# A change to a kernel

A Trainium2 kernel in raw Bass. Each change is traced through the code before it is run; then its result is given, and at the end why.

## The inputs

From the reference program:

~~~python
kernel_name = 'mk_adj_preln_d2_adj_256_6af9d3'
~~~

The reference program's inputs, by name, type and shape:

~~~text
x: float32 [128, 128, 256]
adj: float32 [128, 128, 128]
L0_gnn_weight: float32 [256, 256]
L0_gnn_bias: float32 [256]
L1_gnn_fc_w: float32 [256, 2048]
L1_gnn_fc_b: float32 [2048]
L1_gnn_q_w: float32 [256, 1]
L1_gnn_q_b: float32 [1]
L1_gnn_k_w: float32 [256, 1]
L1_gnn_k_b: float32 [1]
L1_gnn_fp_w: float32 [2048, 256]
L1_gnn_fp_b: float32 [256]
~~~

## The kernel

This version passes the check below. Parts that the changes do not touch are left out, as marked.

~~~python
from contextlib import ExitStack
import concourse.bass as bass
from concourse import mybir
F32 = mybir.dt.float32
F32R = mybir.dt.float32r
ALU = mybir.AluOpType
ACT = mybir.ActivationFunctionType
P = 128
D = 256
DT = D // P
H = 8
J = 2
NEG = 1.0e9
SLOPE = 0.01
EPS = 1e-5
BANK = 512
HC = 4
NC = H // HC
CH = HC * P
KEYS = J * H
ROWS = 2 * H
KQ = 32
WIDE = D + ROWS
PITCH = D + 64
LINE = 64
SPAN = 256
U = 3
RSIZE = 4
WARM = 10
PIECES = ((0, 1), (1, 2), (2, 3), (3, 4), (4, 6), (6, 8))
STARTS = [h for h, _ in PIECES]
A0, A1, A2, B0, B1, B2, SIXTH = range(7)
HERE, THERE = 7, 8
PARTS = 9
LAST = (HERE, THERE)
TERMS = 6
RING = ((B0, -1), (A1, 0), (A2, 0), (THERE, 1), (A0, 0), (B1, 0), (SIXTH, 0), (B2, 0))
TRING = ((3, -1), (0, 0), (1, 0), (2, 0))
BEFORE = ((A0, A1), (A2, SIXTH, HERE)), ((B0, B1), (B2, SIXTH, THERE))
def gnn_pair(nc, graph, identity, head_mask, row_coef, w0, bias0, fc_wT, fc_b, qk_w, q_b, k_b, fp_w, fp_b, out):
    NP = graph.shape[0]
    assert NP == 64
    def has(p):
        return not isinstance(p, int) or 0 <= p < NP
    def is_last(p):
        return isinstance(p, int) and p == NP - 1
    with ExitStack() as ctx:
        def sb(name, shape, dt=F32, align=32):
            return ctx.enter_context(nc.sbuf_tensor(name, shape, dt, align_bytes=align))
        def psum(name, shape):
            return ctx.enter_context(nc.psum_tensor(name, shape, F32))
        def sem(name):
            return ctx.enter_context(nc.semaphore(name))
        def two(name, shape, dt=F32, align=32):
            return [sb(f"{name}{k}", shape, dt, align) for k in range(J)]
        def three(name, shape, dt=F32, align=32):
            return [sb(f"{name}{k}", shape, dt, align) for k in range(U)]
        def three_small(name):
            small = sb(name, [P, U, J])
            return [small[:, k, :] for k in range(U)]
        def sems(name, n):
            return [sem(f"{name}{k}") for k in range(n)]
        ah_hi, ah_lo = three("ah_hi", [P, J, DT, P], F32R, SPAN), three("ah_lo", [P, J, DT, P], F32R, SPAN)
        hT_hi, hT_lo = three("hT_hi", [P, DT, J, P], F32R, SPAN), three("hT_lo", [P, DT, J, P], F32R, SPAN)
        pT_hi, pT_lo = two("pT_hi", [P, H, P], F32R, SPAN), two("pT_lo", [P, H, P], F32R, SPAN)
        fcb = sb("fcb", [P, H * DT], F32, SPAN)
# ... lines 67 to 70 left out
        ident = sb("ident", [P, P], F32, LINE)
        n_hi, n_lo = sb("n_hi", [P, DT, PITCH], F32R, LINE), sb("n_lo", [P, DT, PITCH], F32R, LINE)
        b0_row = sb("b0_row", [P, D])
        qk = sb("qk", [P, DT, 2])
# ... lines 75 to 95 left out
        key_rows = [nc.dram_tensor(f"key_rows{k}", [J * H, P], F32).ap() for k in range(U)]
# ... lines 97 to 114 left out
        h1T = bank1[:].rearrange("p (t j n) -> p t j n", j=J, t=DT)
        here = bank1
        turned = bank1[0:J * H, 3 * P:4 * P]
        ybank_jd = ybank[:].rearrange("p (j d) -> p j d", j=J)
# ... lines 119 to 134 left out
        pe_turn, v_rows = sem("pe_turn"), sem("v_rows")
        pe_g, a_g, v_g = sems("pe_g", PARTS), sems("a_g", PARTS), sems("v_g", PARTS)
        g_keys, v_mx, v_leaky = sems("g_keys", J * NC), sems("v_mx", J * NC), sems("v_leaky", J * NC)
        a_exp, v_rinv, g_norm = sems("a_exp", J * NC), sems("v_rinv", J * NC), sems("g_norm", J * NC)
# ... lines 139 to 141 left out
        def x_of(q):
            return g_in[q][:, 0:J * D].rearrange("p (j d) -> p j d", j=J)
        def adj_of(q):
            return g_in[q][:, J * D:J * D + J * P].rearrange("p (j n) -> p j n", j=J)
        def adjT_of(q):
            return g_in[q][:, J * D + J * P:].rearrange("p (j n) -> p j n", j=J)
        def m_at(m, n, dt, h):
            return m[:, dt, h * D:(h + 1) * D] if h < H - 1 else n[:, dt, 0:D]
        def u_at(n, dt, h):
            return n[:, dt, D:WIDE].rearrange("p (k h) -> p h k", k=2)[:, h, :]
        def g_at(g, last, q, j, h):
            return g[:, j, h * D:(h + 1) * D] if h < H - 1 else last[q][:, j, :]
        def piece(g, n):
            if n == SIXTH:
                return g[:, :, 6 * D:7 * D]
            return g[:, n // 3, n % 3 * BANK:(n % 3 + 1) * BANK]
        def bank_of(n, p):
            bank = gbank[tenant(RING, RSIZE, n, p)[0]]
            return bank[:].rearrange("p (j d) -> p j d", j=J) if n == SIXTH else bank[:]
        def last_bank(j, p):
            return here if j == 0 else gbank[tenant(RING, RSIZE, THERE, p)[0]]
        def steady(eng, step, first, last):
            with eng.Fori(first, last - U + 1, U) as i:
                for k in range(U):
                    step(i + k, (first + k) % U)
        def tenant(ring, size, key, p):
            n = [k for k, s in ring].index(key)
            at = n
            while True:
                at -= size
                back, m = -(at // len(ring)), at % len(ring)
                pair = p - back + ring[m][1] - ring[n][1]
                if has(pair) or (isinstance(pair, int) and pair + len(ring) < 0):
                    break
            return n % size, ring[m][0], pair
        @block.sync
        def _(sp):
            def weights_in(c):
                t = slice(DT * PIECES[c][0], DT * PIECES[c][1])
                at = slice(t.start % H, t.start % H + t.stop - t.start)
                sp.dma_start(fcT_sb[t.start // H][:, at, :], fc_wT[:, t, :]).then_inc(s_weights[c], 16)
            def weights_out(c):
                t = slice(DT * PIECES[c][0], DT * PIECES[c][1])
                at = slice(t.start % H, t.start % H + t.stop - t.start)
                sp.dma_start(fp_sb[t.start // H][:, at, 0:D], fp_w[:, t, :]).then_inc(s_weights[c], 16)
            def load_w0():
                sp.dma_start(w0_f, w0).then_inc(s_w0, 16)
            def load_bias0():
                sp.dma_start(b0_row[:], bias0.partition_broadcast(P)).then_inc(s_b0, 16)
            def load_identity():
                sp.dma_start(ident[:], identity).then_inc(s_ident, 16)
            def load_key_bias():
                sp.dma_start(kqb[:, 0:1], k_b.partition_broadcast(P)).then_inc(s_kqb, 16)
            def load_query_bias():
                sp.dma_start(kqb[:, 1:2], q_b.partition_broadcast(P)).then_inc(s_kqb, 16)
            def load_output_bias():
                sp.dma_start(c_row[:], fp_b.partition_broadcast(P)).then_inc(s_crow, 16)
            def load(p, q):
                if has(p - U):
                    sp.wait_ge(a_h0f, 2 * (p - U + 1))
                    sp.wait_ge(pe_ah, p - U + 1)
                    sp.wait_ge(g_xb, p - U + 1)
                    sp.wait_ge(g_t, p - U + 1)
                if has(p - 1):
                    sp.wait_ge(s_loaded, 16 * (p + 1) - 16)
                sp.dma_start(g_in[q][:], graph[p]).then_inc(s_loaded, 16)
            def store(p):
                sp.wait_ge(g_res, p + 1)
                sp.dma_start(out[p].rearrange("n (j d) -> n j d", j=J), res).then_inc(s_stored, 16)
            def keys_out(p, q):
                sp.wait_ge(v_rows, p + 1)
                sp.dma_start(key_rows[q], rows[:]).then_inc(s_rows, 16)
            def keys_in(p, q, j):
                sp.wait_ge(s_rows, 16 * (p + 1))
                if has(p - 1):
                    sp.wait_ge(s_keys[j], 16 * p)
                if not has(p - 1):
                    sp.wait_ge(v_m, H * DT)
                if isinstance(p, int) and p == U - 1:
                    sp.wait_ge(v_cpart, H)
                sp.dma_start(keys[q][:, j, :, :].rearrange("p h n -> p (h n)"),
                             key_rows[q][j * H:(j + 1) * H, :].rearrange("r n -> (r n)").partition_broadcast(P))\
                  .then_inc(s_keys[j], 16)
            def store_graph(p, j):
                sp.wait_ge(g_res, p + 1 + j)
                sp.dma_start(out[p][:, j * D:(j + 1) * D], res[:, j, :]).then_inc(s_stored, 16)
# ... lines 228 to 274 left out
            def step(i, q):
                load(i + 3, q)
                keys_in(i - 1, (q + 2) % U, 0)
                keys_in(i - 1, (q + 2) % U, 1)
                store(i - 3)
                keys_out(i, q)
# ... lines 281 to 300 left out
                store(61)
                store(62)
                store_graph(63, 0)
                store_graph(63, 1)
            begin()
            steady(sp, step, 6, 60)
            finish()
            sp.wait_ge(s_stored, 16 * (NP + 1))
        @block.tensor
        def _(pe):
            def split(out_ap, pairs, first=True, last=True, part=slice(None)):
                terms = [(w, m) for (wh, wl), (mh, ml) in pairs for w, m in ((wl, mh), (wh, ml), (wh, mh))]
                for n, (w, m) in list(enumerate(terms))[part]:
                    mm = pe.matmul(out_ap, w, m, start=first and n == 0, stop=last and n == len(terms) - 1)
                return mm
            def warm():
                pe.wait_ge(g_ones, 1)
                for n in range(WARM):
                    pe.matmul(tbank[:, 0:P], ones[:], ones[:], start=True, stop=True)
            def fold(n):
                h, dt = n // DT, n % DT
                if dt == 0 and h in STARTS:
                    pe.wait_ge(s_weights[STARTS.index(h)], 32)
                if n == 0:
                    pe.wait_ge(g_qk, 2)
                if n >= RSIZE:
                    pe.wait_ge(v_m, n - RSIZE + 1)
                for kt in range(DT):
                    t = h * DT + kt
                    mm = pe.matmul(gbank[n % RSIZE][:, 0:D + 2], fcT_sb[t // H][:, t % H, dt * P:(dt + 1) * P],
                                   fp_sb[t // H][:, t % H, :], start=kt == 0, stop=kt == DT - 1)
                mm.then_inc(pe_m, 1)
            def key_query_bias():
                pe.wait_ge(v_bias, 4)
                pe.matmul(ybank[:, 0:ROWS], ones[:], b_rows[:], start=True, stop=True).then_inc(pe_bias, 1)
            def output_bias():
                pe.wait_ge(v_kqbias, 1)
                pe.wait_ge(v_cpart, H * DT)
                pe.matmul(ybank[:, 0:D], ones[:], c_part, start=True, stop=True).then_inc(pe_crow, 1)
            def ring_free(n, p):
                bank, m, pair = tenant(RING, RSIZE, n, p)
                if has(pair):
                    pe.wait_ge(v_g[m], pair + 1)
                return gbank[bank]
            def aggregate(p, q):
                pe.wait_ge(a_h0f, 2 * (p + 1))
                if has(p - 1):
                    pe.wait_ge(v_x1, p)
                for j in range(J):
                    for dt in range(DT):
                        mm = pe.matmul(sums[:, j, dt, :], h0_f[q][:, j, dt * P:(dt + 1) * P], adjT_of(q)[:, j, :],
                                       start=True, stop=True)
                mm.then_inc(pe_ah, 1)
            def turn_keys(p, q):
                for j in range(J):
                    pe.wait_ge(v_kq[j], p + 1)
                pe.wait_ge(v_g[HERE], p + 1)
                pe.transpose(turned, kq_sb[q][:, 0, :, :].rearrange("p j h -> p (j h)"), ident[:]).then_inc(pe_turn, 1)
            def transform(p, q):
                pe.wait_ge(v_ah, p + 1)
                if not has(p - 1):
                    pe.wait_ge(v_w0lo, 1)
                for j in range(J):
                    mm = split(out0[:, j, :],
                               [((ah_hi[q][:, j, dt, :], ah_lo[q][:, j, dt, :]), (w0_hi[:, dt, :], w0_lo[:, dt, :]))
                                for dt in range(DT)])
                mm.then_inc(pe_out0, 1)
            def transpose_h(p, q):
                pe.wait_ge(a_h1, 2 * (p + 1))
                if has(p - 1):
                    pe.wait_ge(v_g[HERE], p)
                    pe.wait_ge(v_rows, p)
                    pe.wait_ge(v_hTlo, p)
                else:
                    pe.wait_ge(s_ident, 16)
                for j in range(J):
                    for dt in range(DT):
                        mm = pe.transpose(h1T[:, dt, j, :], h1[q][:, j, dt * P:(dt + 1) * P], ident[:])
                mm.then_inc(pe_zT, 1)
            def h_ready(p):
                pe.wait_ge(v_hTlo, p + 1)
            def folded(p):
                if not has(p - 1):
                    pe.wait_ge(v_m, H * DT)
                    pe.wait_ge(v_ulo, H * DT)
            def last_head(p, q, j):
                bank = here if j == 0 else ring_free(THERE, p)
                folded(p)
                split(bank[:, 0:WIDE],
                      [((hT_hi[q][:, dt, j, :], hT_lo[q][:, dt, j, :]), (n_hi[:, dt, 0:WIDE], n_lo[:, dt, 0:WIDE]))
                       for dt in range(DT)]).then_inc(pe_g[LAST[j]], 1)
            def piece_terms(q, n, out_ap, part):
                j, s = n // 3, slice(n % 3 * BANK, (n % 3 + 1) * BANK)
                return split(out_ap,
                             [((hT_hi[q][:, dt, j, :], hT_lo[q][:, dt, j, :]), (m_hi[:, dt, s], m_lo[:, dt, s]))
                              for dt in range(DT)], part=part)
            def project(p, q, n):
                bank = ring_free(n, p)
                folded(p)
                piece_terms(q, n, bank[:], slice(None)).then_inc(pe_g[n], 1)
            def project_part(p, q, n, first, stop):
                bank = ring_free(n, p)
                folded(p)
                mm = piece_terms(q, n, bank[:], slice(first, stop))
                if stop == TERMS:
                    mm.then_inc(pe_g[n], 1)
            def sixth_heads(p, q):
                bank = ring_free(SIXTH, p)
                folded(p)
                s = slice(6 * D, 7 * D)
                for j in range(J):
                    mm = split(bank[:, j * D:(j + 1) * D],
                               [((hT_hi[q][:, dt, j, :], hT_lo[q][:, dt, j, :]), (m_hi[:, dt, s], m_lo[:, dt, s]))
                                for dt in range(DT)])
                mm.then_inc(pe_g[SIXTH], 1)
            def transpose_p(p, j, c):
                pe.wait_ge(g_norm[NC * j + c], p + 1)
                m, pair = tenant(TRING, 1, NC * j + c, p)[1:]
                if has(pair):
                    pe.wait_ge(v_pT[m], pair + 1)
                for h in range(HC):
                    mm = pe.transpose(tbank[:, h * P:(h + 1) * P], att[j][c][:, h * P:(h + 1) * P], ident[:])
                mm.then_inc(pe_pT[NC * j + c], 1)
            def attend(p, q, j, c):
                pe.wait_ge(v_pT[NC * j + c], p + 1)
                for n in BEFORE[j][c]:
                    pe.wait_ge(v_g[n], p + 1)
                if j == 0 and c == 0 and has(p - 1):
                    pe.wait_ge(v_y, p)
                elif j == 0 and c == 0:
                    pe.wait_ge(v_crow, 1)
                if j == 1 and c == 0 and is_last(p):
                    pe.wait_ge(v_x1, p + 1)
                mm = split(y_last[j] if is_last(p) else ybank_jd[:, j, :],
                           [((pT_hi[j][:, h, :], pT_lo[j][:, h, :]),
                             (g_at(g_hi, last_hi, q, j, h), g_at(g_lo, last_lo, q, j, h)))
                            for h in range(c * HC, (c + 1) * HC)], first=c == 0, last=c == NC - 1)
                if c == NC - 1 and (j == J - 1 or is_last(p)):
                    mm.then_inc(pe_y, 1)
            def begin():
                warm()
                key_query_bias()
                fold(0)
                fold(1)
                fold(2)
                aggregate(0, 0)
                fold(3)
                fold(4)
                fold(5)
                transform(0, 0)
                fold(6)
                fold(7)
                fold(8)
                fold(9)
                fold(10)
                fold(11)
                aggregate(1, 1)
                fold(12)
                fold(13)
                fold(14)
                fold(15)
                transpose_h(0, 0)
                transform(1, 1)
                h_ready(0)
                last_head(0, 0, 0)
                last_head(0, 0, 1)
                aggregate(2, 2)
                turn_keys(0, 0)
                project(0, 0, A1)
                transform(2, 2)
                transpose_h(1, 1)
                project(0, 0, A2)
                h_ready(1)
                last_head(1, 1, 0)
                last_head(1, 1, 1)
                project(0, 0, A0)
                turn_keys(1, 1)
                project(0, 0, B1)
                sixth_heads(0, 0)
                aggregate(3, 0)
                transpose_h(2, 2)
                output_bias()
                project(0, 0, B2)
                project(0, 0, B0)
                transpose_p(0, 0, 0)
                transform(3, 0)
                attend(0, 0, 0, 0)
                transpose_p(0, 0, 1)
                h_ready(2)
                last_head(2, 2, 0)
                project(1, 1, A1)
                attend(0, 0, 0, 1)
                transpose_p(0, 1, 0)
                project(1, 1, A2)
                last_head(2, 2, 1)
                transpose_p(0, 1, 1)
                attend(0, 0, 1, 0)
                project(1, 1, A0)
                transpose_p(1, 0, 0)
                attend(0, 0, 1, 1)
                turn_keys(2, 2)
                project(1, 1, B1)
                transpose_p(1, 0, 1)
                sixth_heads(1, 1)
                project(1, 1, B2)
                attend(1, 1, 0, 0)
                transpose_p(1, 1, 0)
                project(1, 1, B0)
                attend(1, 1, 0, 1)
                project(2, 2, A1)
                project(2, 2, A2)
                aggregate(4, 1)
                transpose_p(1, 1, 1)
                transpose_h(3, 0)
                attend(1, 1, 1, 0)
                h_ready(3)
                last_head(3, 0, 0)
                last_head(3, 0, 1)
                project(2, 2, A0)
                attend(1, 1, 1, 1)
                turn_keys(3, 0)
                project(2, 2, B1)
                transpose_p(2, 0, 0)
                transform(4, 1)
                sixth_heads(2, 2)
                project(2, 2, B2)
                transpose_p(2, 0, 1)
                project(2, 2, B0)
                attend(2, 2, 0, 0)
                transpose_p(2, 1, 0)
                attend(2, 2, 0, 1)
                project(3, 0, A1)
                transpose_p(2, 1, 1)
                transpose_h(4, 1)
                project(3, 0, A2)
                attend(2, 2, 1, 0)
                h_ready(4)
                last_head(4, 1, 0)
                last_head(4, 1, 1)
                project(3, 0, A0)
                attend(2, 2, 1, 1)
                turn_keys(4, 1)
                transpose_p(3, 0, 0)
                project(3, 0, B1)
                aggregate(5, 2)
                sixth_heads(3, 0)
                project(3, 0, B2)
                transpose_p(3, 0, 1)
                transform(5, 2)
                project_part(3, 0, B0, 0, 3)
                attend(3, 0, 0, 0)
                transpose_p(3, 1, 0)
                aggregate(6, 0)
            def step(i, q):
                project_part(i - 1, (q + 2) % U, B0, 3, 6)
                project_part(i, q, A1, 0, 1)
                attend(i - 1, (q + 2) % U, 0, 1)
                transpose_h(i + 1, (q + 1) % U)
                project_part(i, q, A1, 1, 6)
                transpose_p(i - 1, 1, 1)
                project(i, q, A2)
                h_ready(i + 1)
                last_head(i + 1, (q + 1) % U, 0)
                last_head(i + 1, (q + 1) % U, 1)
                project(i, q, A0)
                project_part(i, q, B1, 0, 1)
                attend(i - 1, (q + 2) % U, 1, 0)
                attend(i - 1, (q + 2) % U, 1, 1)
                turn_keys(i + 1, (q + 1) % U)
                transpose_p(i, 0, 0)
                project_part(i, q, B1, 1, 6)
                project_part(i, q, B2, 0, 2)
                sixth_heads(i, q)
                transform(i + 2, (q + 2) % U)
                transpose_p(i, 0, 1)
                project_part(i, q, B2, 2, 6)
                project_part(i, q, B0, 0, 3)
                attend(i, q, 0, 0)
                aggregate(i + 3, q)
                transpose_p(i, 1, 0)
            def finish():
                project_part(60, 0, B0, 3, 6)
                project_part(61, 1, A1, 0, 1)
                attend(60, 0, 0, 1)
                transpose_h(62, 2)
                project_part(61, 1, A1, 1, 6)
                transpose_p(60, 1, 1)
                project(61, 1, A2)
                h_ready(62)
                last_head(62, 2, 0)
                last_head(62, 2, 1)
                project(61, 1, A0)
                project_part(61, 1, B1, 0, 1)
                attend(60, 0, 1, 0)
                attend(60, 0, 1, 1)
                turn_keys(62, 2)
                transpose_p(61, 0, 0)
                project_part(61, 1, B1, 1, 6)
                project_part(61, 1, B2, 0, 2)
                sixth_heads(61, 1)
                transform(63, 0)
                transpose_p(61, 0, 1)
                project_part(61, 1, B2, 2, 6)
                project_part(61, 1, B0, 0, 3)
                attend(61, 1, 0, 0)
                transpose_p(61, 1, 0)
                project_part(61, 1, B0, 3, 6)
                project_part(62, 2, A1, 0, 1)
                attend(61, 1, 0, 1)
                transpose_h(63, 0)
                project_part(62, 2, A1, 1, 6)
                transpose_p(61, 1, 1)
                project(62, 2, A2)
                h_ready(63)
                last_head(63, 0, 0)
                last_head(63, 0, 1)
                project(62, 2, A0)
                project_part(62, 2, B1, 0, 1)
                attend(61, 1, 1, 0)
                attend(61, 1, 1, 1)
                turn_keys(63, 0)
                transpose_p(62, 0, 0)
                project_part(62, 2, B1, 1, 6)
                project_part(62, 2, B2, 0, 2)
                sixth_heads(62, 2)
                transpose_p(62, 0, 1)
                project_part(62, 2, B2, 2, 6)
                project_part(62, 2, B0, 0, 3)
                attend(62, 2, 0, 0)
                transpose_p(62, 1, 0)
                project_part(62, 2, B0, 3, 6)
                project_part(63, 0, A1, 0, 1)
                attend(62, 2, 0, 1)
                project_part(63, 0, A1, 1, 6)
                transpose_p(62, 1, 1)
                project(63, 0, A2)
                project(63, 0, A0)
                project_part(63, 0, B1, 0, 1)
                attend(62, 2, 1, 0)
                attend(62, 2, 1, 1)
                transpose_p(63, 0, 0)
                project_part(63, 0, B1, 1, 6)
                project_part(63, 0, B2, 0, 2)
                sixth_heads(63, 0)
                transpose_p(63, 0, 1)
                project_part(63, 0, B2, 2, 6)
                project_part(63, 0, B0, 0, 3)
                attend(63, 0, 0, 0)
                transpose_p(63, 1, 0)
                project_part(63, 0, B0, 3, 6)
                attend(63, 0, 0, 1)
                transpose_p(63, 1, 1)
                attend(63, 0, 1, 0)
                attend(63, 0, 1, 1)
            begin()
            steady(pe, step, 4, 61)
            finish()
        @block.vector
        def _(dve):
            def fold_low(n):
                h, dt = n // DT, n % DT
                dve.wait_ge(a_m, n + 1)
                dve.wait_ge(a_uhi, n + 1)
                dve.scalar_tensor_tensor(out=u_at(n_lo, dt, h), in0=gbank[n % RSIZE][:, D:D + 2], scalar=-1.0,
                                         in1=u_at(n_hi, dt, h).bitcast(F32), op0=ALU.mult, op1=ALU.subtract)\
                   .then_inc(v_ulo, 1)
                dve.tensor_tensor(m_at(m_lo, n_lo, dt, h), gbank[n % RSIZE][:, 0:D],
                                  m_at(m_hi, n_hi, dt, h).bitcast(F32), ALU.subtract).then_inc(v_m, 1)
            def bias_part(t):
                if t % DT == 0 and t // DT in STARTS:
                    dve.wait_ge(s_weights[STARTS.index(t // DT)], 32)
                if t == 0:
                    dve.wait_ge(s_small, 32)
                    dve.tensor_scalar(c_part, fp_sb[t // H][:, t % H, 0:D], fcb[:, t:t + 1], None, ALU.mult).then_inc(v_cpart, 1)
                else:
                    dve.wait_ge(v_cpart, t)
                    dve.scalar_tensor_tensor(out=c_part, in0=fp_sb[t // H][:, t % H, 0:D], scalar=fcb[:, t:t + 1], in1=c_part,
                                             op0=ALU.mult, op1=ALU.add).then_inc(v_cpart, 1)
            def bias_rows():
                dve.wait_ge(s_small, 32)
                for kt in range(DT):
                    b = fcb[:].rearrange("p (h t) -> p h t", t=DT)[:, :, kt]
                    dve.tensor_tensor(b_part[:, kt, :, :], b.unsqueeze(2).broadcast_to([P, H, 2]),
                                      qk[:, kt, :].unsqueeze(1).broadcast_to([P, H, 2]), ALU.mult).then_inc(v_bias, 1)
                dve.wait_ge(v_bias, 2)
                dve.tensor_tensor(b_sum[:], b_part[:, 0, :, :], b_part[:, 1, :, :], ALU.add).then_inc(v_bias, 1)
                dve.wait_ge(v_bias, 3)
                dve.tensor_copy(b_rows[:].rearrange("p (k h) -> p k h", k=2), b_sum[:].rearrange("p h k -> p k h"))\
                   .then_inc(v_bias, 1)
            def key_query_bias():
                dve.wait_ge(s_kqb, 32)
                dve.wait_ge(pe_bias, 1)
                dve.scalar_tensor_tensor(out=kq_bias[:].rearrange("p (k h) -> p k h", k=2),
                                         in0=ybank[:, 0:ROWS].rearrange("p (k h) -> p k h", k=2), scalar=-1.0,
                                         in1=kqb[:].unsqueeze(2).broadcast_to([P, 2, H]), op0=ALU.mult,
                                         op1=ALU.subtract).then_inc(v_kqbias, 1)
            def w0_low():
                dve.wait_ge(a_w0hi, 1)
                dve.tensor_tensor(w0_lo[:], w0_f, w0_hi[:].bitcast(F32), ALU.subtract).then_inc(v_w0lo, 1)
            def output_row():
                dve.wait_ge(pe_crow, 1)
                dve.wait_ge(s_crow, 16)
                dve.tensor_tensor(c_row[:], c_row[:], ybank[:, 0:D], ALU.add).then_inc(v_crow, 1)
            def stats0(p, q):
                dve.wait_ge(s_loaded, 16 * (p + 1))
                for j in range(J):
                    dve.bn_stats(st0[q][:, j, :], x_of(q)[:, j, :]).then_inc(v_st0, 1)
            def mean0(p, q):
                dve.wait_ge(v_st0, 2 * (p + 1))
                dve.memset(gate[:, q:q + 1], 0.0)
                for j in range(J):
                    dve.bn_aggr(mv0[q][:, j, :], st0[q][:, j, :]).then_inc(v_mv0, 1)
            def ah_rest(p, q):
                dve.wait_ge(a_ahhi, p + 1)
                dve.tensor_tensor(ah_lo[q][:], sums[:], ah_hi[q][:].bitcast(F32), ALU.subtract).then_inc(v_ah, 1)
            def residual0(p, q):
                dve.wait_ge(pe_out0, p + 1)
                dve.wait_ge(g_xb, p + 1)
                if has(p - U):
                    dve.wait_ge(g_res, p - U + 1)
                dve.tensor_tensor(x1[q][:], out0, xb[q][:], ALU.add).then_inc(v_x1, 1)
            def stats1(p, q):
                dve.wait_ge(v_x1, p + 1)
                for j in range(J):
                    dve.bn_stats(st1[q][:, j, :], x1[q][:, j, :]).then_inc(v_st1, 1)
            def mean1(p, q):
                dve.wait_ge(v_st1, 2 * (p + 1))
                dve.memset(gate[:, U + q:U + q + 1], 0.0)
                for j in range(J):
                    dve.bn_aggr(mv1[q][:, j, :], st1[q][:, j, :]).then_inc(v_mv1, 1)
            def hT_low(p, q):
                dve.wait_ge(a_hThi, p + 1)
                dve.tensor_tensor(hT_lo[q][:], h1T[:], hT_hi[q][:].bitcast(F32), ALU.subtract)\
                   .then_inc(v_hTlo, 1)
            def keys_queries(p, q, j):
                dve.wait_ge(a_g[LAST[j]], p + 1)
                if not has(p - 1):
                    dve.wait_ge(v_kqbias, 1)
                dve.tensor_tensor(kq_sb[q][:, :, j, :], last_bank(j, p)[:, D:WIDE].rearrange("p (k h) -> p k h", k=2),
                                  kq_bias[:].rearrange("p (k h) -> p k h", k=2), ALU.add).then_inc(v_kq[j], 1)
            def key_rows_out(p):
                dve.wait_ge(pe_turn, p + 1)
                if has(p - 1):
                    dve.wait_ge(s_rows, 16 * p)
                dve.tensor_copy(rows[:], turned).then_inc(v_rows, 1)
            def last_low(p, q, j):
                dve.wait_ge(a_g[LAST[j]], p + 1)
                dve.tensor_tensor(last_lo[q][:, j, :], last_bank(j, p)[:, 0:D], last_hi[q][:, j, :].bitcast(F32),
                                  ALU.subtract).then_inc(v_g[LAST[j]], 1)
            def g_low(p, n):
                dve.wait_ge(a_g[n], p + 1)
                dve.tensor_tensor(piece(g_lo, n), bank_of(n, p), piece(g_hi, n).bitcast(F32), ALU.subtract)\
                   .then_inc(v_g[n], 1)
            def pT_low(p, j, c):
                dve.wait_ge(a_pT[NC * j + c], p + 1)
                hs = slice(c * HC, (c + 1) * HC)
                rows = tbank[:].rearrange("p (h n) -> p h n", h=HC)
                dve.tensor_tensor(pT_lo[j][:, hs, :], rows, pT_hi[j][:, hs, :].bitcast(F32), ALU.subtract)\
                   .then_inc(v_pT[NC * j + c], 1)
            def mask_min(p, q, j, c):
                a = att[j][c]
                dve.wait_ge(g_keys[NC * j + c], p + 1)
                dve.wait_ge(v_kq[j], p + 1)
                for h in range(HC):
                    s = slice(h * P, (h + 1) * P)
                    r = dve.tensor_scalar(a[:, s], a[:, s], kq_sb[q][:, 1, j, c * HC + h:c * HC + h + 1], None, ALU.add,
                                          ALU.min, accum_out=a[:, CH + h:CH + h + 1])
                r.then_inc(v_mx[NC * j + c], 1)
            def leaky(p, j, c):
                a = att[j][c]
                dve.wait_ge(v_mx[NC * j + c], p + 1)
                dve.scalar_tensor_tensor(out=a, in0=a, scalar=SLOPE, in1=a, op0=ALU.mult, op1=ALU.min)\
                   .then_inc(v_leaky[NC * j + c], 1)
            def inverse(p, j, c):
                dve.wait_ge(a_exp[NC * j + c], p + 1)
                dve.reciprocal(rinv[j][c][:], esum[j][c][:]).then_inc(v_rinv[NC * j + c], 1)
            def add_feats(p, q):
                dve.wait_ge(pe_y, p + 1)
                dve.wait_ge(g_feats, p + 1)
                if has(p - 1):
                    dve.wait_ge(a_th, p)
                else:
                    dve.wait_ge(v_cpart, H * DT)
                dve.tensor_tensor(y, ybank_jd[:], feats_b[q][:], ALU.add).then_inc(v_y, 1)
            def add_feats_graph(p, q, j):
                dve.wait_ge(pe_y, p + 1 + j)
                dve.wait_ge(g_feats, p + 1)
                dve.wait_ge(a_th, p)
                dve.tensor_tensor(y[:, j, :], y_last[j], feats_b[q][:, j, :], ALU.add).then_inc(v_y, 1)
            def begin():
# ... lines 791 to 860 left out
                key_rows_out(1)
                g_low(0, A0)
                mask_min(0, 0, 0, 0)
                mask_min(0, 0, 0, 1)
# ... lines 865 to 901 left out
                add_feats(0, 0)
                g_low(1, A0)
                inverse(1, 1, 0)
                mask_min(1, 1, 1, 1)
# ... lines 906 to 913 left out
                mean1(3, 0)
                g_low(1, B0)
                g_low(1, B2)
                pT_low(1, 1, 0)
                mask_min(2, 2, 0, 1)
                mask_min(2, 2, 0, 0)
                leaky(2, 0, 0)
                hT_low(3, 0)
                pT_low(1, 1, 1)
                leaky(2, 0, 1)
                mask_min(2, 2, 1, 0)
                mask_min(2, 2, 1, 1)
                inverse(2, 0, 0)
                keys_queries(3, 0, 0)
                keys_queries(3, 0, 1)
                last_low(3, 0, 0)
                g_low(2, A1)
                ah_rest(4, 1)
                leaky(2, 1, 1)
                inverse(2, 0, 1)
                add_feats(1, 1)
                key_rows_out(3)
                leaky(2, 1, 0)
                g_low(2, A2)
                last_low(3, 0, 1)
                pT_low(2, 0, 0)
                g_low(2, A0)
                mean0(5, 2)
                residual0(4, 1)
                inverse(2, 1, 0)
                stats1(4, 1)
                inverse(2, 1, 1)
                stats0(6, 0)
                mean1(4, 1)
                mean0(6, 0)
                pT_low(2, 0, 1)
                g_low(2, SIXTH)
                g_low(2, B1)
                g_low(2, B0)
                g_low(2, B2)
                pT_low(2, 1, 0)
                mask_min(3, 0, 0, 0)
                leaky(3, 0, 0)
                hT_low(4, 1)
                g_low(3, A1)
                mask_min(3, 0, 0, 1)
                pT_low(2, 1, 1)
                g_low(3, A2)
                inverse(3, 0, 0)
                leaky(3, 0, 1)
                keys_queries(4, 1, 0)
                keys_queries(4, 1, 1)
                last_low(4, 1, 0)
                last_low(4, 1, 1)
                key_rows_out(4)
                mask_min(3, 0, 1, 0)
                add_feats(2, 2)
                inverse(3, 0, 1)
                leaky(3, 1, 0)
                pT_low(3, 0, 0)
                mask_min(3, 0, 1, 1)
                ah_rest(5, 2)
                leaky(3, 1, 1)
                g_low(3, A0)
                inverse(3, 1, 0)
                pT_low(3, 0, 1)
                residual0(5, 2)
                stats1(5, 2)
                g_low(3, B1)
                mean1(5, 2)
            def step(i, q):
                stats0(i + 3, q)
                g_low(i - 1, SIXTH)
                mean0(i + 3, q)
                inverse(i - 1, 1, 1)
                pT_low(i - 1, 1, 0)
                mask_min(i, q, 0, 0)
                g_low(i - 1, B0)
                g_low(i - 1, B2)
                leaky(i, 0, 0)
                hT_low(i + 1, (q + 1) % U)
                mask_min(i, q, 0, 1)
                mask_min(i, q, 1, 1)
                g_low(i, A1)
                pT_low(i - 1, 1, 1)
                keys_queries(i + 1, (q + 1) % U, 0)
                last_low(i + 1, (q + 1) % U, 0)
                inverse(i, 0, 0)
                leaky(i, 0, 1)
                keys_queries(i + 1, (q + 1) % U, 1)
                last_low(i + 1, (q + 1) % U, 1)
                mask_min(i, q, 1, 0)
                inverse(i, 0, 1)
                g_low(i, A2)
                ah_rest(i + 2, (q + 2) % U)
                add_feats(i - 1, (q + 2) % U)
                key_rows_out(i + 1)
                leaky(i, 1, 0)
                leaky(i, 1, 1)
                pT_low(i, 0, 0)
                g_low(i, A0)
                residual0(i + 2, (q + 2) % U)
                inverse(i, 1, 0)
                stats1(i + 2, (q + 2) % U)
                mean1(i + 2, (q + 2) % U)
                pT_low(i, 0, 1)
                g_low(i, B1)
            def finish():
                g_low(60, SIXTH)
                inverse(60, 1, 1)
                pT_low(60, 1, 0)
                mask_min(61, 1, 0, 0)
                g_low(60, B0)
                g_low(60, B2)
                leaky(61, 0, 0)
                hT_low(62, 2)
                mask_min(61, 1, 0, 1)
                mask_min(61, 1, 1, 1)
                g_low(61, A1)
                pT_low(60, 1, 1)
                keys_queries(62, 2, 0)
                last_low(62, 2, 0)
                inverse(61, 0, 0)
                leaky(61, 0, 1)
                keys_queries(62, 2, 1)
                last_low(62, 2, 1)
                mask_min(61, 1, 1, 0)
                inverse(61, 0, 1)
                g_low(61, A2)
                ah_rest(63, 0)
                add_feats(60, 0)
                key_rows_out(62)
                leaky(61, 1, 0)
                leaky(61, 1, 1)
                pT_low(61, 0, 0)
                g_low(61, A0)
                residual0(63, 0)
                inverse(61, 1, 0)
                stats1(63, 0)
                mean1(63, 0)
                pT_low(61, 0, 1)
                g_low(61, B1)
                g_low(61, SIXTH)
                inverse(61, 1, 1)
                pT_low(61, 1, 0)
                mask_min(62, 2, 0, 0)
                g_low(61, B0)
                g_low(61, B2)
                leaky(62, 0, 0)
                hT_low(63, 0)
                mask_min(62, 2, 0, 1)
                mask_min(62, 2, 1, 1)
                g_low(62, A1)
                pT_low(61, 1, 1)
                keys_queries(63, 0, 0)
                last_low(63, 0, 0)
                inverse(62, 0, 0)
                leaky(62, 0, 1)
                keys_queries(63, 0, 1)
                last_low(63, 0, 1)
                mask_min(62, 2, 1, 0)
                inverse(62, 0, 1)
                g_low(62, A2)
                add_feats(61, 1)
                key_rows_out(63)
                leaky(62, 1, 0)
                leaky(62, 1, 1)
                pT_low(62, 0, 0)
                g_low(62, A0)
                inverse(62, 1, 0)
                pT_low(62, 0, 1)
                g_low(62, B1)
                g_low(62, SIXTH)
                inverse(62, 1, 1)
# ... lines 1088 to 1104 left out
                pT_low(63, 0, 0)
                g_low(63, A0)
                inverse(63, 1, 0)
                pT_low(63, 0, 1)
# ... lines 1109 to 1121 left out
        def _(act):
            def fold_high(n):
                h, dt = n // DT, n % DT
                act.wait_ge(pe_m, n + 1)
                act.activation(m_at(m_hi, n_hi, dt, h), gbank[n % RSIZE][:, 0:D], ACT.Copy).then_inc(a_m, 1)
                act.activation(u_at(n_hi, dt, h), gbank[n % RSIZE][:, D:D + 2], ACT.Copy, scale=-1.0).then_inc(a_uhi, 1)
            def load_key_query():
                act.dma_start(qk[:], qk_w).then_inc(s_small, 16)
            def load_bias():
                act.dma_start(fcb[:], fc_b).then_inc(s_small, 16)
            def w0_high():
                act.wait_ge(s_w0, 16)
                act.activation(w0_hi[:], w0_f, ACT.Copy).then_inc(a_w0hi, 1)
            def h0_relu(p, q):
                act.wait_ge(g_nmr0, p + 1)
                if has(p - U):
                    act.wait_ge(pe_ah, p - U + 1)
                for j in range(J):
                    act.activation(h0_f[q][:, j, :], x_of(q)[:, j, :], ACT.Relu, scale=rs0[q][:, j:j + 1],
                                   bias=nmr0[q][:, j:j + 1]).then_inc(a_h0f, 1)
            def ah_high(p, q):
                act.wait_ge(pe_ah, p + 1)
                act.activation(ah_hi[q][:], sums[:], ACT.Copy).then_inc(a_ahhi, 1)
            def h1_relu(p, q):
                act.wait_ge(g_nmr1, p + 1)
                for j in range(J):
                    act.activation(h1[q][:, j, :], x1[q][:, j, :], ACT.Relu, scale=rs1[q][:, j:j + 1],
                                   bias=nmr1[q][:, j:j + 1]).then_inc(a_h1, 1)
            def hT_high(p, q):
                act.wait_ge(pe_zT, p + 1)
                act.activation(hT_hi[q][:], h1T[:], ACT.Copy).then_inc(a_hThi, 1)
            def last_high(p, q, j):
                act.wait_ge(pe_g[LAST[j]], p + 1)
                act.activation(last_hi[q][:, j, :], last_bank(j, p)[:, 0:D], ACT.Copy).then_inc(a_g[LAST[j]], 1)
            def g_high(p, n):
                act.wait_ge(pe_g[n], p + 1)
                act.activation(piece(g_hi, n), bank_of(n, p), ACT.Copy).then_inc(a_g[n], 1)
            def exp(p, j, c):
                a = att[j][c]
                act.wait_ge(v_leaky[NC * j + c], p + 1)
                for h in range(HC):
                    s = slice(h * P, (h + 1) * P)
                    e = act.activation(a[:, s], a[:, s], ACT.Exp, scale=-1.0, bias=a[:, CH + h:CH + h + 1],
                                       accum_out=esum[j][c][:, h:h + 1])
                e.then_inc(a_exp[NC * j + c], 1)
            def pT_high(p, j, c):
                act.wait_ge(pe_pT[NC * j + c], p + 1)
                rows = tbank[:].rearrange("p (h n) -> p h n", h=HC)
                act.activation(pT_hi[j][:, c * HC:(c + 1) * HC, :], rows, ACT.Copy).then_inc(a_pT[NC * j + c], 1)
            def tanh(p):
                act.wait_ge(v_y, p + 1)
                if has(p - 1):
                    act.wait_ge(a_sg, p)
                act.activation(th, y, ACT.Tanh, scale=0.5).then_inc(a_th, 1)
            def sigmoid(p):
                act.wait_ge(a_th, p + 1)
                if has(p - 1):
                    act.wait_ge(g_res, p)
                act.activation(sg, th, ACT.Copy, scale=0.5, bias=0.5).then_inc(a_sg, 1)
            def tanh_graph(p, j):
                act.wait_ge(v_y, p + 1 + j)
                act.wait_ge(a_sg, p)
                act.activation(th[:, j, :], y[:, j, :], ACT.Tanh, scale=0.5).then_inc(a_th, 1)
            def sigmoid_graph(p, j):
                act.wait_ge(a_th, p + 1 + j)
                act.wait_ge(g_res, p)
                act.activation(sg[:, j, :], th[:, j, :], ACT.Copy, scale=0.5, bias=0.5).then_inc(a_sg, 1)
            def begin():
# ... lines 1190 to 1224 left out
                last_high(1, 1, 1)
                g_high(0, A0)
                h1_relu(2, 2)
                g_high(0, SIXTH)
# ... lines 1229 to 1248 left out
                last_high(2, 2, 1)
                g_high(1, A0)
                exp(1, 1, 0)
                g_high(1, SIXTH)
# ... lines 1253 to 1270 left out
                tanh(1)
                g_high(2, A0)
                sigmoid(1)
                pT_high(2, 0, 0)
# ... lines 1275 to 1290 left out
                last_high(4, 1, 1)
                g_high(3, A0)
                exp(3, 0, 1)
                tanh(2)
# ... lines 1295 to 1310 left out
            def step(i, q):
# ... lines 1312 to 1316 left out
                exp(i, 0, 1)
                g_high(i, A0)
                pT_high(i, 0, 0)
                tanh(i - 1)
# ... lines 1321 to 1334 left out
            def finish():
# ... lines 1336 to 1340 left out
                exp(61, 0, 1)
                g_high(61, A0)
                pT_high(61, 0, 0)
                tanh(60)
# ... lines 1345 to 1361 left out
                exp(62, 0, 1)
                g_high(62, A0)
                pT_high(62, 0, 0)
                tanh(61)
# ... lines 1366 to 1378 left out
                exp(63, 0, 1)
                g_high(63, A0)
                pT_high(63, 0, 0)
                tanh(62)
# ... lines 1383 to 1401 left out
            def fill():
                gp.memset(ones[:], 1.0).then_inc(g_ones, 1)
                gp.memset(neg_half[:], -0.5)
                gp.memset(zero[:], 0.0)
                gp.memset(eps[:], EPS).then_inc(g_fill, 1)
                gp.wait_ge(g_fill, 1)
            def weight_columns():
                gp.wait_ge(s_small, 32)
                for w in fp_sb:
                    gp.tensor_copy(w[:, :, D:D + 2].rearrange("p (h t) k -> p h t k", t=DT),
                                   qk[:].unsqueeze(1).broadcast_to([P, H // 2, DT, 2])).then_inc(g_qk, 1)
            def variance0(p, q):
                gp.wait_ge(v_mv0, 2 * (p + 1))
                gp.tensor_tensor(ve0[q][:], mv0[q][:, :, 1], eps[:].broadcast_to([P, J]), ALU.add).then_inc(g_ve0, 1)
            def minus_mean0(p, q):
                gp.wait_ge(v_mv0, 2 * (p + 1))
                gp.tensor_tensor(nm0[q][:], zero[:].broadcast_to([P, J]), mv0[q][:, :, 0], ALU.subtract)\
                  .then_inc(g_nm0, 1)
            def rstd0(p, q):
                gp.wait_ge(g_ve0, p + 1)
                gp.tensor_tensor(rs0[q][:], ve0[q][:], neg_half[:].broadcast_to([P, J]), ALU.pow).then_inc(g_rs0, 1)
            def shift0(p, q):
                gp.wait_ge(g_rs0, p + 1)
                gp.wait_ge(g_nm0, p + 1)
                gp.tensor_tensor(nmr0[q][:], nm0[q][:], rs0[q][:], ALU.mult).then_inc(g_nmr0, 1)
            def variance1(p, q):
                gp.wait_ge(v_mv1, 2 * (p + 1))
                gp.tensor_tensor(ve1[q][:], mv1[q][:, :, 1], eps[:].broadcast_to([P, J]), ALU.add).then_inc(g_ve1, 1)
            def minus_mean1(p, q):
                gp.wait_ge(v_mv1, 2 * (p + 1))
                gp.tensor_tensor(nm1[q][:], zero[:].broadcast_to([P, J]), mv1[q][:, :, 0], ALU.subtract)\
                  .then_inc(g_nm1, 1)
            def rstd1(p, q):
                gp.wait_ge(g_ve1, p + 1)
                gp.tensor_tensor(rs1[q][:], ve1[q][:], neg_half[:].broadcast_to([P, J]), ALU.pow).then_inc(g_rs1, 1)
            def shift1(p, q):
                gp.wait_ge(g_rs1, p + 1)
                gp.wait_ge(g_nm1, p + 1)
                gp.tensor_tensor(nmr1[q][:], nm1[q][:], rs1[q][:], ALU.mult).then_inc(g_nmr1, 1)
# ... lines 1441 to 1451 left out
            def mask_keys(p, q, j, c):
                gp.wait_ge(s_keys[j], 16 * (p + 1))
                gp.wait_ge(g_t, p + 1)
                if has(p - 1):
                    gp.wait_ge(pe_pT[NC * j + c], p)
                a = att[j][c][:, 0:CH].rearrange("p (h n) -> p h n", h=HC)
                gp.tensor_tensor(a, keys[q][:, j, c * HC:(c + 1) * HC, :],
                                 t_pos[q][:, j, :].unsqueeze(1).broadcast_to([P, HC, P]), ALU.add)\
                  .then_inc(g_keys[NC * j + c], 1)
            def normalise(p, j, c):
                gp.wait_ge(v_rinv[NC * j + c], p + 1)
                a = att[j][c][:, 0:CH].rearrange("p (h n) -> p h n", h=HC)
                gp.tensor_tensor(a, a, rinv[j][c][:].unsqueeze(2).broadcast_to([P, HC, P]), ALU.mult)\
                  .then_inc(g_norm[NC * j + c], 1)
            def feats(p, q):
                gp.wait_ge(a_h1, 2 * (p + 1))
                if not has(p - 1):
                    gp.wait_ge(v_crow, 1)
                if has(p - U):
                    gp.wait_ge(v_y, p - U + 1)
                gp.tensor_tensor(feats_b[q][:], h1[q][:], c_row[:].unsqueeze(1).broadcast_to([P, J, D]), ALU.add)\
                  .then_inc(g_feats, 1)
            def residual1(p, q):
                gp.wait_ge(a_sg, p + 1)
                if has(p - 1):
                    gp.wait_ge(s_stored, 16 * p)
                gp.tensor_tensor(res, sg, x1[q][:], ALU.add).then_inc(g_res, 1)
            def residual1_graph(p, q, j):
                gp.wait_ge(a_sg, p + 1 + j)
                gp.wait_ge(s_stored, 16 * p)
                gp.tensor_tensor(res[:, j, :], sg[:, j, :], x1[q][:, j, :], ALU.add).then_inc(g_res, 1)
# ... lines 1483 to 1700 left out
def kernel(x, adj, L0_gnn_weight, L0_gnn_bias, L1_gnn_fc_w, L1_gnn_fc_b, L1_gnn_q_w, L1_gnn_q_b,
# ... lines 1702 to 1705 left out
    B = x.shape[0]
    NP = B // J
    x, adj = np.asarray(x), np.asarray(adj)
    def by_pair(a):
        return a.reshape(NP, J, P, -1).transpose(0, 2, 1, 3).reshape(NP, P, -1)
    def by_tile(a):
        a = np.asarray(a)
        return np.ascontiguousarray(a.reshape(-1, P, a.shape[-1]).transpose(1, 0, 2))
    graph = np.ascontiguousarray(np.concatenate(
        [by_pair(x), by_pair(adj), by_pair(adj.transpose(0, 2, 1))], axis=2))
    row = np.arange(P)
    j, kind, part = row // KQ, row % KQ // (2 * H), row % (2 * H) // H
    used = j < J
    head_mask = ((row[:, None] % H == np.arange(H)[None, :]) & used[:, None])
    head_mask = np.ascontiguousarray(np.repeat(head_mask[:, :, None], P, axis=2).astype(np.float32))
    key, query = used & (kind == 0), used & (kind == 1)
    coef = np.stack([key, query, -1.0 * (used & (part == 1)), key, query,
                     query & (j == 0), query & (j == 1), key & (j == 0), key & (j == 1), 0 * row],
                    axis=1).astype(np.float32)
# ... lines 1725 to 1740 left out
    args = [nc.dram_tensor(f"{name}_dram", a.shape, F32, kind="ExternalInput").ap() for name, a in arrays.items()]
    out = nc.dram_tensor("out_dram", (NP, P, J * D), F32, kind="ExternalOutput").ap()
    gnn_pair(nc, *args, out)
    got = run_bass_kernel_spmd(nc, [{f"{n}_dram": a for n, a in arrays.items()}], core_ids=[0]).results[0]["out_dram"]
    return np.ascontiguousarray(got.reshape(NP, P, J, D).transpose(0, 2, 1, 3).reshape(B, P, D))
~~~

## The check

Each version is built for the chip and then run in the instruction-level simulator with its race detector on. The run must end, and the outputs must be finite and agree with the reference within bounds. A version can fail by a data race, a semaphore race, a deadlock, NaN or inf, wrong values, a read of memory that it has not written, or a refusal by the build. The simulator fills memory that was never written with NaN and refuses most reads of bytes that still belong to an earlier tile.

## Change 1, to the kernel above

~~~diff
--- before.py
+++ after.py
@@ -383,12 +383,22 @@
                 if not has(p - 1):
                     pe.wait_ge(v_m, H * DT)
                     pe.wait_ge(v_ulo, H * DT)
+            def last_terms(q, j, out_ap, part):
+                return split(out_ap,
+                             [((hT_hi[q][:, dt, j, :], hT_lo[q][:, dt, j, :]), (n_hi[:, dt, 0:WIDE], n_lo[:, dt, 0:WIDE]))
+                              for dt in range(DT)], part=part)
             def last_head(p, q, j):
                 bank = here if j == 0 else ring_free(THERE, p)
                 folded(p)
-                split(bank[:, 0:WIDE],
-                      [((hT_hi[q][:, dt, j, :], hT_lo[q][:, dt, j, :]), (n_hi[:, dt, 0:WIDE], n_lo[:, dt, 0:WIDE]))
-                       for dt in range(DT)]).then_inc(pe_g[LAST[j]], 1)
+                last_terms(q, j, bank[:, 0:WIDE], slice(None)).then_inc(pe_g[LAST[j]], 1)
+            def last_head_and_piece(p, q, i, r):
+                bank = ring_free(A0, i)
+                for n in range(TERMS):
+                    head = last_terms(q, 0, here[:, 0:WIDE], slice(n, n + 1))
+                    if n == TERMS - 1:
+                        head.then_inc(pe_g[HERE], 1)
+                    mm = piece_terms(r, A0, bank[:], slice(n, n + 1))
+                mm.then_inc(pe_g[A0], 1)
             def piece_terms(q, n, out_ap, part):
                 j, s = n // 3, slice(n % 3 * BANK, (n % 3 + 1) * BANK)
                 return split(out_ap,
@@ -560,9 +570,8 @@
                 transpose_p(i - 1, 1, 1)
                 project(i, q, A2)
                 h_ready(i + 1)
-                last_head(i + 1, (q + 1) % U, 0)
+                last_head_and_piece(i + 1, (q + 1) % U, i, q)
                 last_head(i + 1, (q + 1) % U, 1)
-                project(i, q, A0)
                 project_part(i, q, B1, 0, 1)
                 attend(i - 1, (q + 2) % U, 1, 0)
                 attend(i - 1, (q + 2) % U, 1, 1)
@@ -587,9 +596,8 @@
                 transpose_p(60, 1, 1)
                 project(61, 1, A2)
                 h_ready(62)
-                last_head(62, 2, 0)
+                last_head_and_piece(62, 2, 61, 1)
                 last_head(62, 2, 1)
-                project(61, 1, A0)
                 project_part(61, 1, B1, 0, 1)
                 attend(60, 0, 1, 0)
                 attend(60, 0, 1, 1)
@@ -612,9 +620,8 @@
                 transpose_p(61, 1, 1)
                 project(62, 2, A2)
                 h_ready(63)
-                last_head(63, 0, 0)
+                last_head_and_piece(63, 0, 62, 2)
                 last_head(63, 0, 1)
-                project(62, 2, A0)
                 project_part(62, 2, B1, 0, 1)
                 attend(61, 1, 1, 0)
                 attend(61, 1, 1, 1)
@@ -634,7 +641,6 @@
                 project_part(63, 0, A1, 1, 6)
                 transpose_p(62, 1, 1)
                 project(63, 0, A2)
-                project(63, 0, A0)
                 project_part(63, 0, B1, 0, 1)
                 attend(62, 2, 1, 0)
                 attend(62, 2, 1, 1)
~~~

### Trace

1. The diff in order.
- Hunk 1a adds `last_terms`: the same operand pairs as the old `last_head`, with a `part` slice.
- Hunk 1b has `last_head` call it with `slice(None)`.
- Hunk 1c adds `last_head_and_piece(p, q, i, r)`: it alternates six terms into `here` (bank1) with six terms of A0 of pair `i` into a ring bank, and increments `pe_g[HERE]` and `pe_g[A0]`.
- Hunk 2 (`step`) replaces `last_head(i + 1, ..., 0)` with the new function and drops `project(i, q, A0)`.
- Hunk 3 (`finish`, pair 61) does the same with `last_head_and_piece(62, 2, 61, 1)`.
- Hunk 4 (`finish`, pair 62) does the same with `last_head_and_piece(63, 0, 62, 2)`.
- Hunk 5 (`finish`, pair 63) deletes `project(63, 0, A0)` and adds nothing.

2. `last_terms` and `last_head`. `split` builds 2 x 3 = 6 terms, and `TERMS` is 6. With `slice(None)` all six are issued, start on n = 0 and stop on n = 5, and `mm` is the last matmul, which carries `pe_g[LAST[j]]`. Shapes are the old ones: 272 columns of fp32, 1088 bytes, inside one 2 KiB bank. The plain path is equivalent.

3. Does cutting into one-term slices lose the start or stop flag? `list(enumerate(terms))[part]` keeps the original n, so slice(0,1) yields n = 0 with start, and slice(5,6) yields n = 5 with stop. Each slice has one element, so `mm` is always bound. `piece_terms` is defined after the new function in the text, but both are closures called only from `begin`, `step` or `finish`, by which time the name exists.

4. Do two accumulation groups open at once disturb one another? The Trainium skill's PSUM page says a starting matmul clears the written-bits over the whole 2 KiB bank for the quadrants it writes, so the banks decide. `here = bank1`; A0 has index 4 in `RING`, and 4 % 4 = 0 gives `gbank[0]`. `bank1`'s declaration lies in left-out lines, but it is used beside the four ring banks as its own tensor of 512 columns. Two different banks keep their bits apart, so the interleaving gives the same sums.

5. Is `gbank[0]` free when A0 of pair i starts earlier than before? `tenant(RING, 4, A0, i)`: at = 0, back = 0, m = 0, so the earlier tenant is B0 of pair i + (-1) - 0 = i - 1. The wait is `v_g[B0] >= i`. The new function keeps it through `ring_free(A0, i)` ahead of the first term. At i = 4 it demands 4, at i = 30 it demands 30, at i = 62 it demands 62.

6. Can that earlier wait close a cycle, since it now stands in front of the HERE group? On VectorE, `g_low(i - 1, B0)` and `g_low(i - 1, B2)` come before `hT_low(i + 1, ...)` in `step`. TensorE already passes `h_ready(i + 1)` just before, which needs `v_hTlo >= i + 2`. ScalarE, VectorE and GpSimd queues are strict FIFO per the same skill page, and the wait for `a_g[B0]` precedes that hT_low in program order. So B0's release has been waited for by VectorE before hT_low could issue, and no new cycle arises. The THERE group after it keeps its own `ring_free(THERE, i + 1)`, on B2 of pair i - 1.

7. Is `here` safe to overwrite? h1T sits in bank1 and is read by `hT_high` and `hT_low`; `h_ready` waits on `v_hTlo`, which follows `a_hThi`. Earlier users, `turned` and the previous head, were waited for in `transpose_h` (`v_rows`, `v_g[HERE]`). The `pe_g[HERE]` increment comes from the sixth head matmul, while the last A0 matmul writes gbank[0], another bank than the one ScalarE then reads.

8. `folded(p)` is absent from the new function. It issues waits only `if not has(p - 1)`. In the calls p is i + 1, 62 or 63, and has(p - 1) holds. Pairs 0 to 3 went through the old functions. Nothing is lost.

9. Each A0 projection is now counted. `begin` issues A0 for pairs 0, 1, 2, 3: four increments. `steady(pe, step, 4, 61)` runs `Fori(4, 59, 3)`, so i = 4, 7, ..., 58 with three steps each, pairs 4 to 60: 57 increments. `finish` issues it for 61 (hunk 3) and 62 (hunk 4): two. The sum is 4 + 57 + 2 = 63.

10. Does pair 63 get its A0 elsewhere? The new function supplies A0 of the pair before the head's pair. For pair 63 it would need a head of pair 64, which does not exist, and `finish` has no such call. The PE part of `finish` is printed whole: after `project(63, 0, A2)` comes `project_part(63, 0, B1, 0, 1)`. Only `project`, `project_part` and the new function increment `pe_g[A0]`, and none of them does so for pair 63.

11. Who waits for the 64th increment? ScalarE's `finish` prints `g_high(63, A0)`, which does `act.wait_ge(pe_g[n], p + 1)`, that is `pe_g[A0] >= 64`. The value stops at 63. ScalarE halts there, so `a_g[A0]` stays at 63 and VectorE's printed `g_low(63, A0)` waits for 64 without end. On TensorE, `project_part(63, 0, B0, 0, 3)` takes gbank[0] after A0 of pair 63 (at = -4, back = 1, m = 4, pair 63 - 1 + 0 + 1 = 63) and waits `v_g[A0] >= 64`; `attend(63, 0, 0, 0)` has A0 in `BEFORE[0][0]` as well. None of these can pass.

12. Could a race or a wrong value come before? B1 of pair 63 takes gbank[1] after A1 with its own wait, so the missing A0 touches no other bank. No engine proceeds on unready data; all stop on unmet waits. Sync then waits in `store_graph` for pair 63 and `s_stored` never reaches its total.

13. Weighing: the interleaving itself closes in steps 3 to 8. The deleted A0 of the last pair leaves `pe_g[A0]` at 63 against a wait for 64, on every schedule. The run is expected to stop near its end with ScalarE, VectorE and TensorE waiting for ever.

Verdict before the run: it deadlocks (chance of passing: 2 in 100).

### Result

The version deadlocked.

~~~text
DeadlockException: Deadlock detected!
simulate(): machine quiescent with 40 timeline(s) still parked — deadlock:
  core 0 I-2250: parked on SemWait { wait: SyncWait { sync_type: semaphore, id: 221, ant_name: Some("v_pT0"), wait_mode: sem_ge_imm, wait_value: Some(64), wait_reg: None }, receive_overhead_ns: 29 }
  core 0 I-339: parked on SemWait { wait: SyncWait { sync_type: semaphore, id: 229, ant_name: Some("g_res"), wait_mode: sem_ge_imm, wait_value: Some(63), wait_reg: None }, receive_overhead_ns: 0 }
  core 0 I-3466: parked on SemWait { wait: SyncWait { sync_type: semaphore, id: 217, ant_name: Some("a_pT0"), wait_mode: sem_ge_imm, wait_value: Some(64), wait_reg: None }, receive_overhead_ns: 7 }
[cut]
~~~

## Trying a fix

Steps 10 and 11 found it. With `pe_g[A0]` at 63, ScalarE reaches neither `pT_high(63, 0, 0)` nor `tanh(62)`: hence `a_pT0` 64 (`pT_low`), `v_pT0` 64 (`transpose_p(63, 0, 1)`), and `g_res` 63, likely `store(62)`. Pair 63 needs its own A0 projection.

~~~diff
--- before.py
+++ after.py
@@ -642,4 +642,5 @@
                 transpose_p(62, 1, 1)
                 project(63, 0, A2)
+                project(63, 0, A0)
                 project_part(63, 0, B1, 0, 1)
                 attend(62, 2, 1, 0)
~~~

The restored call brings the `pe_g[A0]` increments to 4 + 57 + 2 + 1 = 64, which frees `g_high(63, A0)` and all behind it. Its own wait is `v_g[B0] >= 63`, for B0 of pair 62, issued earlier on TensorE. The interleaving for pairs 4 to 62 stays, and the run had already come through it to pair 63 without a race report. The remaining risk is a wrong value that the deadlock hid; separate banks make that unlikely. Chance of passing: 96 in 100.

The patched version passed the check.

The run confirms the missing projection as the fault and reports no second one; the patched version was not run on a chip. The patch cures the fault: pair 63's product is computed and its increment given. It adds no order beyond what pair 63 had before the change. It gives up none of the interleaving, which still covers pairs 4 to 62, and no other printed place needs mending.

## Why change 1 failed

The rule comes from the code: a wait for at least a count needs that many increments, and each pair's A0 product must be issued once. Before the change every pair had its own `project(..., A0)`, the last one included, so no pair's A0 product came from a call made for a successor's head. A chip (not run) would be harmed too: the Trainium skill's page on hangs names an unsatisfiable semaphore wait as a cause.

The trace in hindsight. Step 10, with the count in step 9, decided it. Two parts are false about where engines stop. Step 11: "VectorE's printed `g_low(63, A0)` waits for 64 without end"; `pT_low(63, 0, 0)` stands before it and parks first. Likewise TensorE parks at `transpose_p(63, 0, 1)`, before the named `project_part(63, 0, B0, 0, 3)`. Step 12: "Sync then waits in `store_graph` for pair 63"; it likely stops earlier, at `store(62)`. The first result shows that the run gets to the last pair without an earlier fault being reported. Step 4 rested on the left-out declaration of `bank1`. The patched version keeps the interleaving of steps 3 to 8 and passed, which bears those steps out.

To carry over. When work of one pair is fused into a call made for the next pair, count the producer's increments through the epilogue, since the last pair has no successor to carry it. Then follow each engine's program order from the unmet wait to find where the others stop.
